# A change to a kernel

A Trainium2 kernel in Tile. Each change is traced through the code before it is run; then its result is given, and at the end why.

## The inputs

The reference program's inputs, by name, type and shape:

~~~text
x: float32 [2, 256, 64, 64]
L0_conv_gn_gamma: float32 [256]
L0_conv_gn_beta: float32 [256]
L0_conv_w_qkv: float32 [768, 256]
L0_conv_w_proj: float32 [256, 256]
L0_conv_b_proj: float32 [256]
L1_conv_W: float32 [256, 4]
L1_conv_b: float32 [256]
L2_conv_w1: float32 [64, 256]
L2_conv_bn1_g: float32 [64]
L2_conv_bn1_b: float32 [64]
L2_conv_bn1_m: float32 [64]
L2_conv_bn1_v: float32 [64]
L2_conv_woff: float32 [27, 64, 3, 3]
L2_conv_boff: float32 [27]
L2_conv_w2: float32 [64, 64, 3, 3]
L2_conv_dcn_b: float32 [64]
L2_conv_bn2_g: float32 [64]
L2_conv_bn2_b: float32 [64]
L2_conv_bn2_m: float32 [64]
L2_conv_bn2_v: float32 [64]
L2_conv_w3: float32 [256, 64]
L2_conv_bn3_g: float32 [256]
L2_conv_bn3_b: float32 [256]
L2_conv_bn3_m: float32 [256]
L2_conv_bn3_v: float32 [256]
L3_conv_gn1_g: float32 [256]
L3_conv_gn1_b: float32 [256]
L3_conv_dw1: float32 [256, 1, 7, 7]
L3_conv_pw1: float32 [18, 256, 1, 1]
L3_conv_pwb1: float32 [18]
L3_conv_w1: float32 [256, 256, 3, 3]
L3_conv_b1: float32 [256]
L3_conv_gn2_g: float32 [256]
L3_conv_gn2_b: float32 [256]
L3_conv_dw2: float32 [256, 1, 7, 7]
L3_conv_pw2: float32 [18, 256, 1, 1]
L3_conv_pwb2: float32 [18]
L3_conv_w2: float32 [256, 256, 3, 3]
L3_conv_b2: float32 [256]
~~~

## The kernel

This version passes the check below. Parts that the changes do not touch are left out, as marked.

~~~python
from collections import deque
from contextlib import ExitStack
import concourse.bass as bass
import concourse.tile as tile
from concourse import mybir
from concourse.bass_utils import run_bass_kernel_spmd
from concourse.masks import make_identity
F32 = mybir.dt.float32
BF16 = mybir.dt.bfloat16
I32 = mybir.dt.int32
AF = mybir.ActivationFunctionType
ALU = mybir.AluOpType
AX = mybir.AxisListType
PSUM = bass.MemoryType.PSUM
DRAM = bass.MemoryType.DRAM
P = 128
B, C, H, W = 2, 256, 64, 64
HW = H * W
NB = HW // 512
CM = 64
K2 = 9
EPS = 1e-5
DWK = 7
GH, GW = H + 1, W + 2
(V_GN0_G, V_GN0_B, V_BPROJ) = (0, 2, 4)
V_BNV, V_BNG, V_BNM, V_BNB = 6, 10, 14, 18
V_DCNB, V_BOFF, V_PWB = 22, 23, 24
V_GN_G, V_GN_B, V_CB = (26, 32), (28, 34), (30, 36)
V_COLS = 38
def interleave(main, side, part):
    n = 0
    for at, _ in enumerate(main):
        while n < 81 * (at + 1) / (72 * part):
            next(side, None)
            n += 1
    for _ in side:
        pass
class Net:
    def __init__(self, ctx, tc, a, out):
        self.tc, self.nc, self.a, self.out = tc, tc.nc, a, out
        nc = self.nc
        const = ctx.enter_context(tc.tile_pool(name="const", bufs=1))
        self.small = ctx.enter_context(tc.tile_pool(name="small", bufs=2))
        dram = ctx.enter_context(tc.tile_pool(name="dram", bufs=1, space=DRAM))
        self.ident = const.tile([P, P], F32, name="ident")
        make_identity(nc, self.ident)
        self.vec = const.tile([P, V_COLS], F32, name="vec")
        nc.sync.dma_start(self.vec, a["vec"])
        self.sel = const.tile([P, 32], F32, name="sel")
        nc.sync.dma_start(self.sel, a["sel"])
        self.shift = const.tile([P, DWK, 32], F32, name="shift")
        nc.sync.dma_start(self.shift, a["shift"])
        self.img2, self.img3, self.x2d = [], [], []
        self.xn_d, self.xa_d = [], []
        for b in range(B):
            self.img2.append(dram.tile([GH * GW, 2 * CM], F32, name=f"img2_{b}"))
            self.img3.append(dram.tile([GH * GW, 2 * C], F32, name=f"img3_{b}"))
            self.x2d.append(dram.tile([C, HW], F32, name=f"x2d_{b}"))
            self.xn_d.append(dram.tile([C, HW], F32, name=f"xn_{b}"))
            self.xa_d.append(dram.tile([C, HW], F32, name=f"xa_{b}"))
        self.share_d = [dram.tile([16, P], F32, name=f"share_d{n}") for n in range(2)]
        vec = self.vec
        self.bn_s = const.tile([P, 4], F32, name="bn_s")
        self.bn_t = const.tile([P, 4], F32, name="bn_t")
        rstd = self.rsqrt(vec[:, V_BNV : V_BNV + 4], 4)
        nc.vector.tensor_mul(self.bn_s, rstd, vec[:, V_BNG : V_BNG + 4])
        m = self.small.tile([P, 4], F32, name="bn_m")
        nc.vector.tensor_copy(m, vec[:, V_BNM : V_BNM + 4])
        nc.vector.tensor_sub(m[:, 1:2], m[:, 1:2], vec[:, V_DCNB : V_DCNB + 1])
        nc.vector.tensor_mul(m, m, self.bn_s)
        nc.vector.tensor_sub(self.bn_t, vec[:, V_BNB : V_BNB + 4], m)
    def zero_borders(self, zero):
        nc = self.nc
        for imgs, ch in ((self.img2, CM), (self.img3, C)):
            for img in imgs:
                v = img.rearrange("(y x) (s c) -> y x s c", x=GW, c=ch)
                nc.sync.dma_start(v[0, 1 : W + 1, 0, :], zero[:W, :ch])
                nc.sync.dma_start(v[GH - 1, 1 : W + 1, 1, :], zero[:W, :ch])
                flat = img.rearrange("(y x) f -> y x f", x=GW)
                nc.sync.dma_start(flat[:, 0, :], zero[:GH, : 2 * ch])
                nc.sync.dma_start(flat[:, GW - 1, :], zero[:GH, : 2 * ch])
    def rsqrt(self, v, n):
        nc = self.nc
        ve = self.small.tile([P, n], F32, name="rs_v")
        nc.vector.tensor_scalar_add(ve, v, EPS)
        s = self.small.tile([P, n], F32, name="rs_s")
        nc.scalar.activation(s, ve, AF.Sqrt)
        r = self.small.tile([P, n], F32, name="rs_r")
        nc.vector.reciprocal(r, s)
        t = self.small.tile([P, n], F32, name="rs_t")
# ... lines 91 to 95 left out
    def norm_stats(self):
        return self.small.tile([P, 2, NB, self.nc.vector.BN_STATS_DIM], F32, name="gn_stats")
    def norm_scale(self, stats, mask, g_col, b_col, ps):
        nc, small, vec = self.nc, self.small, self.vec
        mv = small.tile([P, 2, nc.vector.BN_AGGR_DIM], F32, name="gn_mv")
        for cb in range(2):
            nc.vector.bn_aggr(mv[:, cb, :], stats[:, cb].rearrange("p i s -> p (i s)"))
        mean = small.tile([P, 2], F32, name="gn_mean")
        pm = ps([P, 2])
        nc.tensor.matmul(pm, lhsT=mask, rhs=mv[:, :, 0], start=True, stop=True)
        nc.vector.tensor_copy(mean, pm)
        e = small.tile([P, 2], F32, name="gn_e")
# ... lines 108 to 110 left out
        pv = ps([P, 2])
        nc.tensor.matmul(pv, lhsT=mask, rhs=e, start=True, stop=True)
        rstd = self.rsqrt(pv, 2)
        sc = small.tile([P, 2], F32, name="gn_sc")
        nc.vector.tensor_mul(sc, rstd, vec[:, g_col : g_col + 2])
        sh = small.tile([P, 2], F32, name="gn_sh")
# ... lines 117 to 136 left out
    def attention(self, bott):
        tc, nc, a = self.tc, self.nc, self.a
        with ExitStack() as ctx:
            wp = ctx.enter_context(tc.tile_pool(name="att_w", bufs=1))
            work = ctx.enter_context(tc.tile_pool(name="att_work", bufs=2))
            one = ctx.enter_context(tc.tile_pool(name="att_one", bufs=1))
            xp = ctx.enter_context(tc.tile_pool(name="att_x", bufs=4))
            qp = ctx.enter_context(tc.tile_pool(name="att_q", bufs=2))
            kp = ctx.enter_context(tc.tile_pool(name="att_k", bufs=5))
            vp = ctx.enter_context(tc.tile_pool(name="att_v", bufs=6))
            ep = ctx.enter_context(tc.tile_pool(name="att_e", bufs=4))
            etp = ctx.enter_context(tc.tile_pool(name="att_et", bufs=2))
            bt = bott.pools(ctx)
            psc = ctx.enter_context(tc.tile_pool(name="att_sc", bufs=2, space=PSUM))
            ptp = ctx.enter_context(tc.tile_pool(name="att_tt", bufs=2, space=PSUM))
            pav = ctx.enter_context(tc.tile_pool(name="att_av", bufs=1, space=PSUM))
            pms = ctx.enter_context(tc.tile_pool(name="att_pm", bufs=1, space=PSUM))
# ... lines 154 to 159 left out
            def ps(shape):
                return pms.tile(shape, F32, name="pm")
            def rows(t):
                return t.rearrange("(cb p) n -> p cb n", p=P)
            def block(src, i, pool=xp, name="xb"):
                t = pool.tile([P, 2, 512], F32, name=name)
                nc.sync.dma_start(t, rows(src)[:, :, 512 * i : 512 * i + 512])
                return t
            first = [block(a["x"][0], i) for i in range(4)]
            wqkv = wp.tile([P, 2, 3 * C], F32, name="wqkv")
            nc.sync.dma_start(wqkv, a["wqkv"])
            gmask = wp.tile([P, P], F32, name="gmask")
            nc.sync.dma_start(gmask, a["gmask"][:, 0, :])
            wproj = wp.tile([P, 2, C], F32, name="wproj")
            nc.sync.dma_start(wproj, a["wproj"])
            wpos = wp.tile([5, C], F32, name="wpos")
            nc.sync.dma_start(wpos, a["wpos"])
            zero = ep.tile([P, 2, 512], F32, name="e")
            nc.gpsimd.memset(zero, 0.0)
            self.zero_borders(zero.rearrange("p u n -> p (u n)"))
            halves = [slice(0, 64), slice(64, 128)]
            units = [(b, hp) for b in range(B) for hp in range(2)]
            q, k, v = {}, {}, {}
            def stats_of(b, blocks):
                stats = self.norm_stats()
                for i, t in enumerate(blocks):
                    for cb in range(2):
                        nc.vector.bn_stats(stats[:, cb, i, :], t[:, cb, :])
                    yield
                yield self.norm_scale(stats, gmask, V_GN0_G, V_GN0_B, ps)
            def normalize(b, i, coef):
                t = block(a["x"][b], i)
                for cb in range(2):
                    nc.scalar.activation(
                        t[:, cb, :], t[:, cb, :], AF.Identity,
                        scale=coef[0][:, cb : cb + 1], bias=coef[1][:, cb : cb + 1],
                    )
                nc.sync.dma_start(rows(self.xn_d[b])[:, :, 512 * i : 512 * i + 512], t)
                return t
            def prepare(b):
                for coef in stats_of(b, (block(a["x"][b], i) for i in range(NB))):
                    yield True
                for i in range(NB):
                    normalize(b, i, coef)
                    yield True
            def make_q(u, i, x, dst):
                hp = units[u][1]
                for cb in range(2):
                    nc.tensor.matmul(
                        dst, lhsT=wqkv[:, cb, hp * P : hp * P + P], rhs=x[:, cb, :],
                        start=(cb == 0), stop=(cb == 1),
                    )
                t, s = (qp.tile([P, 512], F32, name=n) for n in ("q", "qs"))
                nc.scalar.mul(t, dst, 64**-0.5)
                for j in range(2):
                    nc.sync.dma_start(s[halves[j], :], t[halves[1 - j], :])
                q[u, i] = (t, s)
            def keys(u, h, x, dst):
                at = C + units[u][1] * P + 64 * h
                for cb in range(2):
                    for j in range(2):
                        nc.tensor.matmul(
                            dst[halves[j], :],
                            lhsT=wqkv[:, cb, at : at + 64],
                            rhs=x[j][:, cb, :],
                            start=(cb == 0),
                            stop=(cb == 1),
                        )
            def values(u, x, dst):
                at = 2 * C + units[u][1] * P
                for n in range(4):
                    for cb in range(2):
                        nc.tensor.matmul(
                            dst[:, n * P : (n + 1) * P],
                            lhsT=x[:, cb, n * P : (n + 1) * P],
                            rhs=wqkv[:, cb, at : at + P],
                            start=(cb == 0),
                            stop=(cb == 1),
                        )
            def tiles(t):
                return t.rearrange("p (t c) -> p t c", c=P)
            def begin():
# ... lines 242 to 245 left out
                for c in range(4):
# ... lines 247 to 249 left out
                    pk = psc.tile([P, 2, 512], F32, name="sc")
                    k[0].append(kp.tile([P, 2, 512], F32, name="k"))
# ... lines 252 to 254 left out
                    pv = psc.tile([P, 2, 512], F32, name="sc")
                    v[0].append(vp.tile([P, 8, P], F32, name="v"))
# ... lines 257 to 262 left out
            def due(at, f):
                own.setdefault(at, deque()).append(f)
            def plan_unit(u):
                n0 = u * per_unit
                x = {}
                def load(key, i, b):
                    x.setdefault(key, []).append(block(self.xn_d[b], i))
                b = units[u][0]
                for i in range(1, NB):
# ... lines 272 to 281 left out
                def key(c, h):
                    if h == 0:
                        k.setdefault(u + 1, []).append(kp.tile([P, 2, 512], F32, name="k"))
                    pk = ps([P, 512])
                    keys(u + 1, h, x[c], pk)
                    nc.scalar.copy(k[u + 1][c][:, h, :], pk)
                def value(c, j):
                    if j == 0:
                        v.setdefault(u + 1, []).append(vp.tile([P, 8, P], F32, name="v"))
                    pv = ps([P, 512])
                    values(u + 1, x[c][j], pv)
                    nc.scalar.copy(v[u + 1][c][:, 4 * j : 4 * j + 4, :], tiles(pv))
# ... lines 294 to 299 left out
            class Block:
                def __init__(self, u, i):
                    self.u, self.i = u, i
                    self.low = work.tile([P, 4, 4], F32, name="low")
                    self.sum = work.tile([P, 4, 4], F32, name="sum")
                    at = u * per_unit + 16 * i
                    due(at + 15, self.compare)
                    due(at + 16, self.weights)
                    due(at + 18, self.spread)
                    due(at + 22, self.combine)
                    if i % 2:
                        due(at + 19, self.fetch)
                        due(at + 27, lambda: self.project(0))
                        due(at + 28, lambda: self.project(1))
                        if units[u][1] == 1:
                            due(at + 30, self.second_layer)
                def product(self, c, av):
                    if c == 0:
                        self.o = one.tile([P, 4, 256], F32, name="o")
                    nc.vector.tensor_copy(self.o[:, c, :], av)
                def compare(self):
                    low = one.tile([P, 4], F32, name="lowest")
                    nc.vector.tensor_reduce(low, self.low, AX.X, ALU.min)
                    self.w = work.tile([P, 4, 4], F32, name="w")
                    nc.vector.tensor_tensor(
                        self.w, low.unsqueeze(2).to_broadcast([P, 4, 4]), self.low, ALU.subtract
                    )
                    nc.scalar.activation(self.w, self.w, AF.Exp)
                def weights(self):
                    w = self.w
                    nc.vector.tensor_mul(self.sum, self.sum, w)
                    total = one.tile([P, 4], F32, name="total")
                    nc.vector.tensor_reduce(total, self.sum, AX.X, ALU.add)
                    nc.vector.reciprocal(total, total)
                    self.share = work.tile([P, 2, 4, 2], F32, name="share")
# ... lines 335 to 341 left out
                def spread(self):
                    pt = ps([P, 512])[:16, :P]
                    nc.tensor.transpose(pt, self.share.rearrange("p h c t -> p (h c t)"), self.ident)
                    t = one.tile([16, P], F32, name="shares")
                    nc.vector.tensor_copy(t, pt)
                    d = self.share_d[self.i % 2]
                    nc.sync.dma_start(d, t)
                    self.f = one.tile([P, 4, 256], F32, name="f")
                    for h in range(2):
                        src = d[8 * h : 8 * h + 8].rearrange("(c t) q -> c (t q)", t=2)
                        nc.sync.dma_start(
                            self.f[halves[h]], src.unsqueeze(0).to_broadcast([64, 4, 256])
                        )
                def combine(self):
                    o = self.o
                    nc.gpsimd.tensor_mul(o, o, self.f)
                    nc.gpsimd.tensor_add(o[:, 0:2], o[:, 0:2], o[:, 2:4])
                    if self.i % 2 == 0:
                        Block.avs = one.tile([P, 512], F32, name="avs")
                    self.av = Block.avs
                    half = 256 * (self.i % 2)
                    nc.gpsimd.tensor_add(self.av[:, half : half + 256], o[:, 0], o[:, 1])
                def fetch(self):
                    b, hp = units[self.u]
                    i = self.i // 2
                    self.res = block((self.xn_d, self.xa_d)[hp][b], i, one, "res")
                    if hp == 0:
                        self.pos = one.tile([5, 2, C], F32, name="pos")
                        nc.sync.dma_start(self.pos, a["pos"][:, 2 * i : 2 * i + 2, :])
                def project(self, ob):
# ... lines 372 to 374 left out
                    pp = ps([P, 512])
                    nc.tensor.matmul(
                        pp, lhsT=wproj[:, hp, oc], rhs=self.av, start=True, stop=(hp == 1)
                    )
                    res = self.res[:, ob, :]
                    if hp == 0:
                        for n in range(2):
                            nc.tensor.matmul(
                                pp[:, n * C : (n + 1) * C],
                                lhsT=self.pos[:, n, oc],
                                rhs=wpos,
                                start=False,
                                stop=(n == 1),
                            )
                        nc.vector.scalar_tensor_tensor(
                            res, pp, self.vec[:, V_BPROJ + ob : V_BPROJ + ob + 1], res,
                            ALU.add, ALU.add,
                        )
                    else:
                        nc.vector.tensor_add(res, res, pp)
                    if ob == 1:
                        nc.sync.dma_start(
                            rows(self.xa_d[b])[:, :, 512 * i : 512 * i + 512], self.res
                        )
                def second_layer(self):
                    bott.first(units[self.u][0], self.i // 2, self.res, bt, ps)
            Block.share_d, Block.xn_d, Block.xa_d = self.share_d, self.xn_d, self.xa_d
            Block.ident, Block.vec = self.ident, self.vec
            blocks = {}
            def parts(n):
                u, r = divmod(n, per_unit)
                return u, r // 16, r % 16 // 4, r % 4 // 2, r % 2
            def scores(n):
                u, i, c, t, h = parts(n)
                if n % 16 == 0:
                    blocks[n // 16] = Block(u, i)
                s = psc.tile([P, 2, 512], F32, name="sc")
                at = 256 * (i % 2) + P * t
                for j in range(2):
                    nc.tensor.matmul(
                        s[:, j, :],
                        lhsT=q[u, i // 2][int(h != j)][halves[j], at : at + P],
                        rhs=k[u][c][halves[j], h, :],
                        start=True,
                        stop=True,
                    )
                s = s.rearrange("p j n -> p (j n)")
                low = blocks[n // 16].low[:, 2 * t + h, c : c + 1]
                nc.vector.tensor_reduce(low, s, AX.X, ALU.max, negate=True)
                return s
            def exponentials(n, s):
                u, i, c, t, h = parts(n)
                e = ep.tile([P, 2, 512], F32, name="e")
                blk, g = blocks[n // 16], 2 * t + h
                nc.scalar.activation(
                    e.rearrange("p j n -> p (j n)"), s, AF.Exp,
                    bias=blk.low[:, g, c : c + 1], accum_out=blk.sum[:, g, c : c + 1],
                )
                return e
            def turn(e):
                out = []
                for j in range(2):
                    pt = ptp.tile([P, 4, P], F32, name="tt")
                    for m in range(4):
                        nc.tensor.transpose(pt[:, m, :], e[:, j, m * P : (m + 1) * P], self.ident)
                    out.append(pt)
                return out
            def keep(n, pts):
                u, i, c, t, h = parts(n)
                if n % 4 == 0:
                    ets[n // 4] = etp.tile([P, 8, 2, 256], F32, name="et")
                for j, pt in enumerate(pts):
                    dst = ets[n // 4][:, 4 * j : 4 * j + 4, h, P * t : P * t + P]
                    if j and u < 2:
                        nc.vector.tensor_copy(dst, pt)
                    else:
                        nc.scalar.copy(dst, pt)
            def attend(n):
                j, part = divmod(n, 4)
                u, i, c, _, _ = parts(4 * j)
                if part == 0:
                    now["av"] = pav.tile([P, 256], F32, name="av")
                for m in (2 * part, 2 * part + 1):
                    for h in range(2):
                        nc.tensor.matmul(
                            now["av"][halves[h], :],
                            lhsT=v[u][c][:, m, halves[h]],
                            rhs=ets[j][:, m, h, :],
                            start=(m == 0),
                            stop=(m == 7),
                        )
                if part == 3:
                    blocks[j // 4].product(c, now["av"])
                    del ets[j]
            ets, now = {}, {}
            back = []
            def background(count):
                for g in list(back):
                    while count:
                        r = next(g, None)
                        if r is None:
                            back.remove(g)
                            break
                        if not r:
                            break
                        count -= 1
            begin()
            pts, e = {}, {}
            for n in range(2):
                e[n] = exponentials(n, scores(n))
            n = 0
            while n < last + 4 or back or any(own.values()):
                u, d = divmod(n, per_unit)
                if d == 0 and u < len(units):
                    plan_unit(u)
                    if u == 0:
                        back.append(prepare(1))
                    if u == 1:
                        back.append(bott.before(0, bt, ps))
                    if u == 2:
                        back.append(bott.conv(0, bt, ps))
                    if u == 3:
                        back.insert(0, bott.before(1, bt, ps))
                def small(at):
                    steps = own.pop(at, ())
                    for f in steps:
                        f()
                    if not steps and u > 1:
                        background(1)
                if n - 1 in pts:
                    keep(n - 1, pts.pop(n - 1))
                ahead = [(m, scores(m)) for m in (n + 2, n + 3) if m < last]
                small(n)
                for m in range(2):
                    if n < last:
                        pts[n + m] = turn(e.pop(n + m))
                    if ahead:
                        at, sc = ahead.pop(0)
                        e[at] = exponentials(at, sc)
                    if m == 0:
# ... lines 515 to 523 left out
    def corners(self, i, pt, mask, base, idx, w4, pool):
        nc = self.nc
        p = pool.tile([P, 4, K2, 2], F32, name="pos")
        off = pt[:, :, 0 : 2 * K2].rearrange("p j (k t) -> p j k t", t=2)
        nc.vector.tensor_tensor(p, off, base[:, 4 * i : 4 * i + 4], ALU.add)
        if mask:
            mk = pool.tile([P, 4, K2], F32, name="mask")
# ... lines 531 to 536 left out
        whole = pool.tile([P, 4, K2, 2], I32, name="whole")
        nc.vector.tensor_copy(whole, p)
        f = pool.tile([P, 4, K2, 2], F32, name="floor")
        nc.vector.tensor_copy(f, whole)
        g = pool.tile([P, 4, K2, 2], F32, name="above")
# ... lines 542 to 544 left out
        w = pool.tile([P, 2, 4, K2, 2], F32, name="wt")
        nc.vector.tensor_tensor(w[:, 1], p, f, ALU.subtract)
        nc.vector.tensor_scalar(w[:, 0], w[:, 1], -1.0, 1.0, ALU.mult, ALU.add)
        at = pool.tile([P, 4, K2], F32, name="at")
# ... lines 549 to 559 left out
    def offsets(self, i, srcs, wt, bias, base, idx, w4, pool, ods, pdw, ps):
        nc, half, size = self.nc, DWK // 2, DWK
        m = size * 2 * K2
        pd = pdw.tile([P, 512], F32, name="pd")
        order = [half] + [t for t in range(size) if t != half]
        n = 0
        for s, src in enumerate(srcs):
            for t in order:
                y = 8 * i + t - half
                r0, r1 = max(0, -y), min(8, H - y)
                nc.tensor.matmul(
                    pd[:m, r0 * W : r1 * W],
                    lhsT=wt(s, t),
# ... lines 573 to 579 left out
        wide = ods[i % 2]
        nc.scalar.copy(wide[:m, :, half : half + W], pd[:m].rearrange("p (r w) -> p r w", w=W))
        pz = ps([P, 512])
        sums = pz.rearrange("p (r w) -> p r w", w=W)
        for t in range(size):
            g = t % 4
            nc.tensor.matmul(
                sums[32 * g : 32 * g + 32],
                lhsT=self.shift[:m, t, :],
# ... lines 589 to 593 left out
        od = pool.tile([P, 512], F32, name="od")
        nc.scalar.activation(od, pz, AF.Identity, bias=bias)
        pt = ps([P, 4, 32])
        for j in range(4):
            nc.tensor.matmul(
                pt[:, j, :], lhsT=od[:, j * P : (j + 1) * P], rhs=self.sel, start=True, stop=True
            )
        yield
        yield from self.corners(i, pt, False, base, idx[:, i], w4[:, i], pool)
    def gather(self, dst, img, idx):
        self.nc.gpsimd.indirect_dma_start(
            out=dst,
            out_offset=None,
            in_=img,
            in_offset=bass.IndirectOffsetOnAxis(ap=idx, axis=0),
        )
    def weigh(self, dst, four, w, ch):
        nc = self.nc
        nc.scalar.mul(dst, four[:, 0:ch], w[:, 0:1])
        for c in range(1, 4):
            nc.vector.scalar_tensor_tensor(
                dst, four[:, c * ch : (c + 1) * ch], w[:, c : c + 1], dst, ALU.mult, ALU.add
            )
    def sample_conv(self, img, idx, w4, wc, pools, finish):
        nc = self.nc
        gp, sp, tp, ptp, pop = pools
        outs = {}
        def products(i, k, st):
            if k == 0:
                outs[i] = pop.tile([P, 2, 512], F32, name="out")
            for c in range(2):
                for ob in range(2):
                    nc.tensor.matmul(
                        outs[i][:, ob, :],
                        lhsT=wc[k][:, c, ob * P : ob * P + P],
                        rhs=st[:, c, :],
                        start=(k == 0 and c == 0),
                        stop=(k == K2 - 1 and c == 1),
                    )
            if k == K2 - 1:
                finish(i, outs.pop(i))
        def evacuate(pt):
            st = tp.tile([P, 2, 512], F32, name="st")
            nc.scalar.copy(st, pt)
            return st
        before = None
        for i in range(NB):
            for k in range(K2):
                sampled = []
                for j in range(4):
                    s = sp.tile([P, C], F32, name="smp")
                    four = gp.tile([P, 4 * C], F32, name="four")
                    self.gather(four, img, idx[:, i, j, k : k + 1])
                    self.weigh(s, four, w4[:, i, j, k, :], C)
                    sampled.append(s)
                if before is not None:
                    st = evacuate(before[2])
                pt = ptp.tile([P, 2, 512], F32, name="pt")
                for c in range(2):
                    for j in range(4):
                        nc.tensor.transpose(
                            pt[:, c, j * P : (j + 1) * P],
                            sampled[j][:, c * P : c * P + P],
                            self.ident,
                        )
                if before is not None:
                    products(*before[:2], st)
                before = (i, k, pt)
                yield
        products(*before[:2], evacuate(before[2]))
        yield
    class Bottleneck:
        GROUPS = [(0, 1), (2, 3), (4, 5), (6, 7), (8,)]
        AHEAD = 4
        CORNERS = 11
        def __init__(self, ctx, net):
            self.net = net
            nc, a, tc = net.nc, net.a, net.tc
            wp = ctx.enter_context(tc.tile_pool(name="bt_w", bufs=1))
            self.corner = ctx.enter_context(tc.tile_pool(name="bt_c", bufs=self.CORNERS))
            self.idx, self.w4 = {}, {}
            self.h, self.blocks, self.done = {}, [0] * B, set()
            self.w1 = wp.tile([P, 2, CM], F32, name="w1")
            nc.sync.dma_start(self.w1, a["bw1"])
            self.woff = wp.tile([CM, K2, 32], F32, name="woff")
            nc.sync.dma_start(self.woff, a["woff"])
            self.w2 = wp.tile([P, 5, CM], F32, name="w2")
            nc.sync.dma_start(
                self.w2[:, 0:4, :], a["bw2"][0:512].rearrange("(c p) o -> p c o", p=P)
            )
            nc.sync.dma_start(self.w2[0:64, 4, :], a["bw2"][512:576])
            self.w3 = wp.tile([CM, C], F32, name="w3")
            nc.sync.dma_start(self.w3, a["bw3"])
            self.base = wp.tile([P, HW // P, K2, 2], F32, name="base")
            nc.sync.dma_start(self.base, a["base"])
            self.boff = wp.tile([P, 1], F32, name="boff")
            nc.vector.memset(self.boff, 0.0)
            nc.vector.tensor_copy(self.boff[32:64], net.vec[0:32, V_BOFF : V_BOFF + 1])
            self.od = wp.tile([P, 512], F32, name="bod")
            nc.gpsimd.memset(self.od, 0.0)
        def pools(self, ctx):
            tc = self.net.tc
            return {
                n: ctx.enter_context(tc.tile_pool(name=f"bt_{n}", bufs=bufs))
                for n, bufs in (("g", 5), ("s", 8), ("t", 6), ("h", 3), ("x", 2), ("work", 1))
            }
        def block(self, pool, src, i):
            t = pool.tile([P, 2, 512], F32, name="bx")
            self.net.nc.sync.dma_start(
                t, src.rearrange("(cb p) n -> p cb n", p=P)[:, :, 512 * i : 512 * i + 512]
            )
            return t
        def first(self, b, i, x, pools, ps):
            net, nc, h = self.net, self.net.nc, self.h
            s, t = net.bn_s, net.bn_t
            def rows(i):
                if (b, i) not in h:
                    h[b, i] = pools["h"].tile([CM, 10 * W], F32, name="h")
                return h[b, i]
            pc = ps([P, 512])
            for cb in range(2):
                nc.tensor.matmul(
                    pc[:CM], lhsT=self.w1[:, cb, :], rhs=x[:, cb, :],
                    start=(cb == 0), stop=(cb == 1),
                )
            where = [(rows(i), 1, 0, 8)]
            if i > 0:
                where.append((rows(i - 1), 9, 0, 1))
            if i < NB - 1:
                where.append((rows(i + 1), 0, 7, 1))
            for dst, r, r0, n in where:
                nc.scalar.activation(
                    dst[:, r * W : (r + n) * W], pc[:CM, r0 * W : (r0 + n) * W], AF.Relu,
                    scale=s[:CM, 0:1], bias=t[:CM, 0:1],
                )
            self.blocks[b] = i + 1
        def before(self, b, pools, ps):
            net, nc = self.net, self.net.nc
            work, h = pools["work"], self.h
            img = net.img2[b].rearrange("(y x) (s c) -> y x s c", x=GW, c=CM)
            def image(i):
                pt = ps([P, 4, CM])
                for j in range(4):
                    nc.tensor.transpose(
                        pt[:, j, :], h[b, i][:, W + j * P : W + j * P + P], net.ident[:CM, :CM]
                    )
                t = work.tile([P, 4, CM], F32, name="imgt")
                nc.vector.tensor_copy(t, pt)
                for r in range(2):
                    for s in range(2):
                        y0 = 8 * i + r + 1 - s
                        dst = img[y0 : y0 + 7 : 2, 1 : W + 1, s, :].rearrange("j x c -> x j c")
                        nc.sync.dma_start(dst, t[64 * r : 64 * r + 64, :, :])
            def offsets(i):
                pd = ps([P, 512])
                src = h.pop((b, i))
                for n, t in enumerate((1, 0, 2)):
                    y = 8 * i + t - 1
                    r0, r1 = max(0, -y), min(8, H - y)
                    nc.tensor.matmul(
                        pd[:96, r0 * W : r1 * W],
                        lhsT=self.woff[:, 3 * t : 3 * t + 3, :].rearrange("p t o -> p (t o)"),
# ... lines 756 to 772 left out
                for j in range(4):
                    nc.tensor.matmul(
                        pt[:, j, :], lhsT=self.od[:96, j * P : (j + 1) * P], rhs=net.sel[:96],
                        start=True, stop=True,
                    )
                idx = self.idx[b, i] = self.corner.tile([P, 4, K2], I32, name="bidx")
                w4 = self.w4[b, i] = self.corner.tile([P, 4, K2, 4], F32, name="bw4")
                for _ in net.corners(i, pt, True, self.base, idx, w4, work):
                    yield "any"
            for i in range(NB):
# ... lines 783 to 790 left out
        def conv(self, b, pools, ps):
# ... lines 792 to 794 left out
            for i in range(NB):
                for g in range(5):
                    for j in range(4) if g < 4 else (0, 2):
                        steps.append((i, g, (j,) if g < 4 else (j, j + 1)))
            fours = {}
            def gather(n):
                if n < len(steps):
                    i, g, js = steps[n]
                    fours[n] = pools["g"].tile([P, 2, 4, CM], F32, name="bfour")
                    for m, (j, k) in enumerate((j, k) for j in js for k in self.GROUPS[g]):
                        net.gather(fours[n][:, m].rearrange("p s c -> p (s c)"), net.img2[b], self.idx[b, i][:, j, k : k + 1])
            def weigh(n):
                i, g, js = steps[n]
                four, ks = fours.pop(n), self.GROUPS[g]
                w = self.w4[b, i]
                w = w[:, js[0], ks[0] : ks[0] + 2, :] if g < 4 else w[:, js[0] : js[0] + 2, ks[0], :]
                nc.vector.tensor_tensor(
                    four, four, w.unsqueeze(3).to_broadcast([P, 2, 4, CM]), ALU.mult
                )
                return four
            def add(n, four, sampled):
                i, g, js = steps[n]
                sm = pools["s"].tile([P, 2, CM], F32, name="bsmp")
                nc.vector.tensor_reduce(sm, four.rearrange("p n c f -> p n f c"), AX.X, ALU.add)
                if g < 4:
                    sampled.append(sm.rearrange("p n f -> p (n f)"))
                else:
                    sampled.extend(sm[:, m, :] for m in range(2))
            def transpose(g, sampled):
                n = CM * len(self.GROUPS[g])
                pt = ps([P, 512])
                for j, sm in enumerate(sampled):
                    nc.tensor.transpose(pt[:n, j * P : (j + 1) * P], sm[:, :n], net.ident)
                st = pools["t"].tile([P, 512], F32, name="bst")
                nc.scalar.copy(st[:n], pt[:n])
                return st
            def second(sts):
                out = ps([P, 512])
                for g, st in enumerate(sts):
                    n = CM * len(self.GROUPS[g])
                    nc.tensor.matmul(
                        out[:CM], lhsT=self.w2[:n, g, :], rhs=st[:n], start=(g == 0), stop=(g == 4)
                    )
                h2 = pools["t"].tile([P, 512], F32, name="bst")[:CM]
                nc.scalar.activation(h2, out[:CM], AF.Relu, scale=s[:CM, 1:2], bias=t[:CM, 1:2])
                return h2
            def third(ob, h2, x):
                pc = ps([P, 512])
                nc.tensor.matmul(
                    pc, lhsT=self.w3[:, ob * P : ob * P + P], rhs=h2, start=True, stop=True
                )
                xs = x[:, ob, :]
                nc.vector.scalar_tensor_tensor(
                    xs, pc, s[:, 2 + ob : 3 + ob], xs, ALU.mult, ALU.add
                )
                nc.vector.tensor_scalar(xs, xs, t[:, 2 + ob : 3 + ob], 0.0, ALU.add, ALU.max)
            while b not in self.done:
                yield False
            for n in range(self.AHEAD):
                gather(n)
                yield "a"
            sampled, sts, last = [], [], deque()
            for n, (i, g, js) in enumerate(steps):
                gather(n + self.AHEAD)
                if g == 0 and js == (0,):
                    x = self.block(pools["x"], net.xa_d[b], i)
                four = weigh(n)
                yield "b"
                add(n, four, sampled)
                if last:
                    last.popleft()()
                yield "a"
                if js[-1] < 3:
                    continue
                last.append(lambda g=g, sm=sampled: sts.append(transpose(g, sm)))
                sampled = []
                if g == 4:
                    def finish(i=i, x=x):
                        h2 = second(sts)
                        sts.clear()
                        yield "any"
                        for ob in range(2):
                            third(ob, h2, x)
                            if ob == 1:
                                nc.sync.dma_start(
                                    net.x2d[b].rearrange("(cb p) n -> p cb n", p=P)[
                                        :, :, 512 * i : 512 * i + 512
                                    ],
                                    x,
                                )
                            yield "ba"[ob]
                    last.popleft()()
                    del self.idx[b, i]
                    yield "any"
                    yield from finish()
    def deform(self, bott):
        tc, nc, a = self.tc, self.nc, self.a
        with ExitStack() as ctx:
            wp = ctx.enter_context(tc.tile_pool(name="df_w", bufs=1))
            work = ctx.enter_context(tc.tile_pool(name="df_work", bufs=2))
            gp = ctx.enter_context(tc.tile_pool(name="df_g", bufs=9))
            sp = ctx.enter_context(tc.tile_pool(name="df_s", bufs=8))
            tp = ctx.enter_context(tc.tile_pool(name="df_t", bufs=2))
            pmisc = ctx.enter_context(tc.tile_pool(name="df_pm", bufs=1, space=PSUM))
            pdw = ctx.enter_context(tc.tile_pool(name="df_pd", bufs=1, space=PSUM))
            ptp = ctx.enter_context(tc.tile_pool(name="df_pt", bufs=2, space=PSUM))
            pop = ctx.enter_context(tc.tile_pool(name="df_po", bufs=1, space=PSUM))
            T = DWK * DWK
            def ps(shape):
                return pmisc.tile(shape, F32, name="pm")
            x = {}
            def load(b, pool):
                x[b] = pool.tile([P, 2, HW], F32, name=f"x{b}")
                src = self.x2d[b].rearrange("(cb p) n -> p cb n", p=P)
                for i in range(4):
                    cols = slice(1024 * i, 1024 * i + 1024)
                    nc.sync.dma_start(x[b][:, :, cols], src[:, :, cols])
            load(0, wp)
            ods = [wp.tile([P, 8, W + DWK - 1], F32, name=f"wide{n}") for n in range(2)]
            for t in ods:
                nc.gpsimd.memset(t, 0.0)
            gmask = wp.tile([P, P], F32, name="gmask")
            nc.sync.dma_start(gmask, a["gmask"][:, 1, :])
            base = bott.base
            idx = [wp.tile([P, NB, 4, K2], I32, name=f"didx{b}") for b in range(B)]
            w4 = [wp.tile([P, NB, 4, K2, 4], F32, name=f"dw4{b}") for b in range(B)]
            def offset_weights(l):
                dw = wp.tile([P, 2, T], F32, name="dw")
                nc.sync.dma_start(dw, a["dw"][l])
                pw = wp.tile([P, 2, 2 * K2], F32, name="pw")
                nc.sync.dma_start(pw, a["pw"][l])
                wf = wp.tile([P, 2, T, 2 * K2], F32, name="wf")
                for cb in range(2):
                    nc.vector.tensor_tensor(
                        wf[:, cb],
                        dw[:, cb].unsqueeze(2).to_broadcast([P, T, 2 * K2]),
                        pw[:, cb].unsqueeze(1).to_broadcast([P, T, 2 * K2]),
                        ALU.mult,
                    )
                return wf
            def conv_weights(l):
                src = a["dcw"][l].rearrange("(c p) o -> p c o", p=P)
                wc = []
                for k in range(K2):
                    wc.append(wp.tile([P, 2, C], F32, name=f"wc{k}"))
                    nc.sync.dma_start(wc[k], src[:, 2 * k : 2 * k + 2, :])
                return wc
            def write_image(b):
                v = self.img3[b].rearrange("(y x) (s c) -> y x s c", x=GW, c=C)
                for i in range(NB):
                    t = work.tile([P, 4, C], F32, name="imgt")
                    for g in range(2):
                        pt = ps([P, 2, C])
                        for j in range(2):
                            px = (4 * i + g * 2 + j) * P
                            for cb in range(2):
                                nc.tensor.transpose(
                                    pt[:, j, cb * P : cb * P + P],
                                    x[b][:, cb, px : px + P],
                                    self.ident,
                                )
                        nc.vector.tensor_copy(t[:, g * 2 : g * 2 + 2, :], pt)
                        yield
                    for r in range(2):
                        for s in range(2):
                            y0 = 8 * i + r + 1 - s
                            dst = v[y0 : y0 + 7 : 2, 1 : W + 1, s, :].rearrange("j x c -> x j c")
                            nc.sync.dma_start(dst, t[64 * r : 64 * r + 64, :, :])
            def before(b, l, wf):
                self.group_norm(x[b], gmask, V_GN_G[l], V_GN_B[l], AF.Relu, ps)
                yield
                yield from write_image(b)
                for i in range(NB):
                    yield from self.offsets(
                        i,
                        [x[b][:, cb, :] for cb in range(2)],
                        lambda s, row: wf[:, s, DWK * row : DWK * row + DWK, :].rearrange(
                            "p t o -> p (t o)"
                        ),
                        self.vec[:, V_PWB + l : V_PWB + l + 1],
                        base, idx[b], w4[b], work, ods, pdw, ps,
                    )
            def finish(b, l, i, out):
                cols = slice(512 * i, 512 * i + 512)
                for ob in range(2):
                    bias = self.vec[:, V_CB[l] + ob : V_CB[l] + ob + 1]
                    if l == 0:
                        nc.scalar.activation(
                            x[b][:, ob, cols], out[:, ob, :], AF.Identity, bias=bias
                        )
                    else:
                        rows = slice(ob * P, ob * P + P)
                        res = work.tile([P, 512], F32, name="res")
                        nc.sync.dma_start(res, self.x2d[b][rows, cols])
                        nc.vector.scalar_tensor_tensor(
                            res, out[:, ob, :], bias, res, ALU.add, ALU.add
                        )
                        nc.sync.dma_start(self.out[b, rows, cols], res)
            def conv(b, l, wc):
                return self.sample_conv(
                    self.img3[b], idx[b], w4[b], wc, (gp, sp, tp, ptp, pop),
                    lambda i, out: finish(b, l, i, out),
                )
            wf, wc = offset_weights(0), conv_weights(0)
            first = conv(0, 0, wc)
            with ExitStack() as inner:
                second = bott.conv(1, bott.pools(inner), ps)
                for _ in before(0, 0, wf):
                    next(second, None)
                    next(second, None)
                for n, _ in enumerate(second):
                    if n % 8 == 7:
                        next(first, None)
            load(1, ctx.enter_context(tc.tile_pool(name="df_x1", bufs=1)))
            interleave(first, before(1, 0, wf), 0.6)
            wf = offset_weights(1)
            interleave(conv(1, 0, wc), before(0, 1, wf), 0.93)
            wc = conv_weights(1)
            interleave(conv(0, 1, wc), before(1, 1, wf), 0.93)
            for _ in conv(1, 1, wc):
                pass
    def run(self):
        with ExitStack() as ctx:
            bott = self.Bottleneck(ctx, self)
            self.attention(bott)
            self.deform(bott)
def _layout(i):
    import numpy as np
    def cols(v):
        v = np.asarray(v).reshape(-1)
        n = (v.size + P - 1) // P
        out = np.zeros((n, P), v.dtype)
        out.reshape(-1)[: v.size] = v
        return out.T
    vec = ["L0_conv_gn_gamma", "L0_conv_gn_beta", "L0_conv_b_proj"]
    for s in ("v", "g", "m", "b"):
        vec += [f"L2_conv_bn{n}_{s}" for n in (1, 2, 3)]
    vec += ["L2_conv_dcn_b", "L2_conv_boff", "L3_conv_pwb1", "L3_conv_pwb2"]
    for n in (1, 2):
        vec += [f"L3_conv_gn{n}_g", f"L3_conv_gn{n}_b", f"L3_conv_b{n}"]
    def blocks(w):
        return w.reshape(2, P, -1).transpose(1, 0, 2)
    def padded(w):
        out = np.zeros((*w.shape[:-1], 32), w.dtype)
        out[..., : w.shape[-1]] = w
        return out
    def taps(w):
        return w.reshape(w.shape[0], w.shape[1], -1).transpose(2, 1, 0).reshape(-1, w.shape[0])
    arrays = {
        "x": i["x"].reshape(B, C, HW),
        "vec": np.concatenate([cols(i[n]) for n in vec], 1),
        "wqkv": blocks(i["L0_conv_w_qkv"].T),
        "wproj": blocks(i["L0_conv_w_proj"].T),
        "wpos": np.concatenate([i["L1_conv_W"].T, i["L1_conv_b"][None]], 0),
        "bw1": blocks(i["L2_conv_w1"].T),
        "woff": padded(i["L2_conv_woff"].reshape(27, CM, K2).transpose(1, 2, 0)),
        "bw2": taps(i["L2_conv_w2"]),
        "bw3": i["L2_conv_w3"].T,
# ... lines 1053 to 1058 left out
    one = np.arange(P)
# ... lines 1060 to 1062 left out
    row = one[:, None, None] - 2 * K2 * np.arange(DWK)[None, :, None]
# ... lines 1064 to 1074 left out
    at = np.arange(C)[None, :] * 16 + np.arange(16)[:, None]
# ... lines 1076 to 1080 left out
def kernel(**inputs):
# ... lines 1082 to 1085 left out
    aps = {
        n[3:]: nc.dram_tensor(n, v.shape, mybir.dt.from_np(v.dtype), kind="ExternalInput").ap()
        for n, v in arrays.items()
    }
    out = nc.dram_tensor("out", (B, C, HW), F32, kind="ExternalOutput").ap()
# ... lines 1091 to 1095 left out
~~~

## The check

Each version is built for the chip and then run in the instruction-level simulator with its race detector on. The run must end, and the outputs must be finite and agree with the reference within bounds. A version can fail by a data race, a semaphore race, a deadlock, NaN or inf, wrong values, a read of memory that it has not written, or a refusal by the build. The simulator fills memory that was never written with NaN and refuses most reads of bytes that still belong to an earlier tile. Tile gives a tile its slot at its first write; tiles of one tag take their slots in the order in which the code first writes them, while other ready work may be reordered; a deadlock over slots is found when the kernel is built. The race detector takes semaphore waits and drains, with what follows from them, as order. Queue order serves between TensorE's matmuls and transposes, except in the row-tile case below; on another engine it does not order a compute instruction's write after an earlier compute instruction's read, whatever the distance. It also counts as data races, when nothing orders them, two engines on one PSUM bank and 32-partition quadrant, reads included; two matmuls from different row tiles of one tiling mode into one bank and quadrant; and two Pool instructions in which different Q7 cores both read or both write the same 16 partitions, the cores being counted from each operand's start partition. A wait on an engine's compute instruction covers its earlier compute instructions. Most reads of SBUF or PSUM bytes last written under another tensor's name are refused, padding included.

## Change 1, to the kernel above

~~~diff
--- before.py
+++ after.py
@@ -432,19 +432,22 @@
                 )
                 return e
             def turn(e):
-                out = []
-                for j in range(2):
-                    pt = ptp.tile([P, 4, P], F32, name="tt")
-                    for m in range(4):
-                        nc.tensor.transpose(pt[:, m, :], e[:, j, m * P : (m + 1) * P], self.ident)
-                    out.append(pt)
+                out = [ptp.tile([P, 8, 64], F32, name="tt") for _ in range(2)]
+                for m in range(8):
+                    for half, pt in zip(halves, out):
+                        nc.tensor.transpose(
+                            pt[:, m, :],
+                            e[half, m // 4, m % 4 * P : m % 4 * P + P],
+                            self.ident[half, half],
+                        )
                 return out
             def keep(n, pts):
                 u, i, c, t, h = parts(n)
                 if n % 4 == 0:
                     ets[n // 4] = etp.tile([P, 8, 2, 256], F32, name="et")
                 for j, pt in enumerate(pts):
-                    dst = ets[n // 4][:, 4 * j : 4 * j + 4, h, P * t : P * t + P]
+                    at = P * t + 64 * j
+                    dst = ets[n // 4][:, :, h, at : at + 64]
                     if j and u < 2:
                         nc.vector.tensor_copy(dst, pt)
                     else:
@@ -664,7 +667,6 @@
         yield
     class Bottleneck:
         GROUPS = [(0, 1), (2, 3), (4, 5), (6, 7), (8,)]
-        AHEAD = 4
         CORNERS = 11
         def __init__(self, ctx, net):
             self.net = net
@@ -691,11 +693,12 @@
             nc.vector.tensor_copy(self.boff[32:64], net.vec[0:32, V_BOFF : V_BOFF + 1])
             self.od = wp.tile([P, 512], F32, name="bod")
             nc.gpsimd.memset(self.od, 0.0)
-        def pools(self, ctx):
+        def pools(self, ctx, gathers=5):
+            self.ahead = gathers - 1
             tc = self.net.tc
             return {
                 n: ctx.enter_context(tc.tile_pool(name=f"bt_{n}", bufs=bufs))
-                for n, bufs in (("g", 5), ("s", 8), ("t", 6), ("h", 3), ("x", 2), ("work", 1))
+                for n, bufs in (("g", gathers), ("s", 8), ("t", 6), ("h", 3), ("x", 2), ("work", 1))
             }
         def block(self, pool, src, i):
             t = pool.tile([P, 2, 512], F32, name="bx")
@@ -850,12 +853,13 @@
                 nc.vector.tensor_scalar(xs, xs, t[:, 2 + ob : 3 + ob], 0.0, ALU.add, ALU.max)
             while b not in self.done:
                 yield False
-            for n in range(self.AHEAD):
+            ahead = self.ahead
+            for n in range(ahead):
                 gather(n)
                 yield "a"
             sampled, sts, last = [], [], deque()
             for n, (i, g, js) in enumerate(steps):
-                gather(n + self.AHEAD)
+                gather(n + ahead)
                 if g == 0 and js == (0,):
                     x = self.block(pools["x"], net.xa_d[b], i)
                 four = weigh(n)
@@ -998,7 +1002,7 @@
             wf, wc = offset_weights(0), conv_weights(0)
             first = conv(0, 0, wc)
             with ExitStack() as inner:
-                second = bott.conv(1, bott.pools(inner), ps)
+                second = bott.conv(1, bott.pools(inner, 9), ps)
                 for _ in before(0, 0, wf):
                     next(second, None)
                     next(second, None)
~~~

### Trace

1. Hunks, in order.
 - `turn`: two `tt` tiles reshaped from [P,4,P] to [P,8,64]. Sixteen transposes with K=64 per call instead of eight with K=128, alternating `halves` and `self.ident[half, half]`.
 - `keep`: destination in `et` becomes `[:, :, h, at : at + 64]`, with `at = P*t + 64*j`.
 - `AHEAD` is removed from the class.
 - `pools` takes `gathers=5`, sets `self.ahead = gathers - 1`, and sizes `bt_g` with it.
 - `conv` reads `ahead = self.ahead` after its wait loop; both uses of `AHEAD` become `ahead`.
 - `deform` calls `bott.pools(inner, 9)`.

2. Indices of `turn`. Here `e` is [P,2,512] with queries on partitions, and keys on j and n. For m=0: `e[half, 0, 0:128]`; m=3: `e[half, 0, 384:512]`; m=4: `e[half, 1, 0:128]`; m=7: `e[half, 1, 384:512]`. Each is [64,128], so `out = in.T @ identity` is [128,64], the shape of `pt[:, m, :]`. The old key block number was 4*j+m; the new m is that same number. `self.ident[64:128, 64:128]` is a 64×64 identity block, written by `make_identity`. Both operands start on partition 64, so row tile 64 is legal. `scores` already runs K=64 matmuls on `halves[1]`, and `image` already transposes K=64 inputs.

3. Indices of `keep`. pt[j] holds queries 64j..64j+63, for all eight key blocks. For t=0 the columns are 0..63 and 64..127; for t=1 they are 128..191 and 192..255. The old run was P*t..P*t+127, so the union is identical. `dst` is [P,8,64] with step 512, matching `pt`. Four calls (t, h) times two copies fill all of `et` before `attend` reads `ets[j][:, m, h, :]`. Values are unchanged.

4. Do two row tiles meet in one PSUM bank? `pt` is 8*64*4 = 2048 bytes, exactly one bank, and `ptp` has bufs=2, so the two live tiles hold two banks. Row tile 0 writes only `out[0]`, row tile 64 only `out[1]`, and the interleaving therefore alternates banks. The Trainium skill's PSUM page forbids different row tiles in one bank at the same time and allows different banks. The total is psc 4, ptp 2, pav 1, pms 1 = 8 banks, as before.

5. Could the next call's `out[0]` land in the slot last used by `out[1]`, with queue order not covering the change of row tile? The slot frees only after its copy in `keep`. That copy waited for the m=7 transpose of that tile, which covers the earlier ones, and the new tile's m=0 transpose waits for that copy. So the two row tiles are ordered through the ACT or DVE copy, whichever slot is taken. Later transposes into the tile come from the same row tile, in queue order.

6. Written bits: each transpose starts a group and nothing accumulates in `tt`. Clearing the bank's bits leaves earlier columns' data, so packing eight transposes in one bank is sound.

7. ACT copying `out[0]` and DVE copying `out[1]` for u<2: different banks, so no collision. Their `et` bytes are disjoint 64-column runs. PE reads of `e` by both row tiles are only reads; the next ACT write into that `e` slot waits for the last PE reader.

8. Does taking both `tt` slots at once make a slot cycle? Previously `out[1]` was first written after four transposes; now it follows one. Both slots of call n+1 need the two copies of `keep(n)`, which depend on transposes of n and on an `et` slot, never on turn n+1. The place of the second `keep` lies in lines left out; the old code also needed both slots inside one call, so the set of needed releases is the same and the new order adds no edge from a copy back to a later transpose.

9. Lookahead state. `attention` calls `bott.pools(ctx)`, giving ahead = 4. `conv(0)` starts there and copies it into a local. The main loop runs until `back` is empty, so conv(0) ends before `deform` calls `pools(inner, 9)`, giving ahead = 8 before conv(1)'s first `next`. `AHEAD` has no printed reader left.

10. Slots of `bfour`. There are 18 steps per block, 144 in all. Prologue: gathers 0..7 take 8 slots. n=0: gather(8) takes the ninth, then weigh(0) and add(0) release slot 0. n=1: gather(9) takes that one. At n=70: live 70..78, nine. n=136: gather(144) is skipped by `if n < len(steps)`. `bufs` = ahead+1 holds throughout. For `idx[1, i]`, gathers run ahead of `del self.idx[b, i]`, so a deleted entry is never needed; all entries exist since `done` holds 1 before conv passes its loop.

11. Yield counts: conv(1) gives four more "a" yields. `first` moves on every eighth yield of `second`, at most one step more or less, and only after `before(0, 0, wf)` has ended. `interleave` copes with any remainder.

12. SBUF in `deform`, bytes per partition, padded to 32.
 - const: 512+160+128+896+32+32 = 1760.
 - small, two bufs of printed tags: 2*(384+10*32) = 1408.
 - bt_w: 512+1152+1280+1024+2304+32+2048 = 8352.
 - bt_c: 11*(160+576) = 8096.
 - df_w: 32768+4480+512+2304+9216+416+160+7072+18432 = 75360.
 - df_work: 2*(4096+2048+2048+4*288+576+160) = 20160.
 - df_g 36864, df_s 8192, df_t 8192.
 - inner: g 9*2048 = 18432, s 4096, t 12288, x 8192 = 43008; `h` and `work` get no tile here.
 - Sum: 168384+43008 = 211392. The Trainium skill's SBUF page gives about 208 KiB usable, so about 1400 bytes are left. Parts of `corners`, `rsqrt`, `norm_scale` and `group_norm` are left out and could hold further small tags; a [P,4,K2] tile would cost 320 and a [P,4,K2,2] tile 576. The printed lines fit.

13. After `inner` closes, `df_x1` takes 32768 where 43008 stood, so the later phase has room.

14. Engine order in `deform`: gather(n+8) on Pool waits for add(n-9+8), that is the DVE reduce of step n-1, issued earlier. Gathers of `first` depend on their own `four` slots, freed by `weigh`. No edge points forward in the program.

15. Weighing. The riskiest new access is row tile 64's transposes beside row tile 0's; it is closed by `out = [ptp.tile([P, 8, 64], ...) for _ in range(2)]`, which gives each row tile its own bank. The remaining doubt is the space sum, about 1400 bytes from the limit with some tags unseen. The forecast is that the version passes, with a build refusal for space as the next likeliest result.

Verdict before the run: it passes the check (chance of passing: 82 in 100).

### Result

The version passed the check. It also gave the right result on a Trainium2 chip.

## Why change 1 passed

A near version failed with a data race:

~~~text
PsumBankConflict: PSUM bank conflict (core 0): PE WRITE(tt_464) and the earlier PE WRITE(tt_464) both use PSUM bank 4, partitions 0-31, and nothing orders them: the earlier instruction is PE instruction #109 and engine PE is only synchronized with PE instructions through #104. PSUM collision: two Tensor Engine matmuls from different row tiles (stationary operands at SBUF partitions 0 and 64, tiling mode 64x128) write the same PSUM bank quadrant (partitions 0-127 and 0-127) without ordering. The PE array runs different row tiles of one tiling mode concurrently; on trn2 this is NRT error 1004 (PSUM_COLLISION) at 4 or more fp32 columns per matmul and silently wrong sums at 1-2 columns.
[cut]
~~~

From that version to this one:

~~~diff
--- before.py
+++ after.py
@@ -433,14 +433,12 @@
                 return e
             def turn(e):
-                out = [ptp.tile([P, 4, P], F32, name="tt") for _ in range(2)]
-                for m in range(4):
-                    for n in range(2):
-                        for j in range(2):
-                            half = halves[n ^ j]
-                            nc.tensor.transpose(
-                                out[j][:, m, half],
-                                e[half, j, m * P : (m + 1) * P],
-                                self.ident[half, half],
-                            )
+                out = [ptp.tile([P, 8, 64], F32, name="tt") for _ in range(2)]
+                for m in range(8):
+                    for half, pt in zip(halves, out):
+                        nc.tensor.transpose(
+                            pt[:, m, :],
+                            e[half, m // 4, m % 4 * P : m % 4 * P + P],
+                            self.ident[half, half],
+                        )
                 return out
             def keep(n, pts):
@@ -449,5 +447,6 @@
                     ets[n // 4] = etp.tile([P, 8, 2, 256], F32, name="et")
                 for j, pt in enumerate(pts):
-                    dst = ets[n // 4][:, 4 * j : 4 * j + 4, h, P * t : P * t + P]
+                    at = P * t + 64 * j
+                    dst = ets[n // 4][:, :, h, at : at + 64]
                     if j and u < 2:
                         nc.vector.tensor_copy(dst, pt)
~~~

The change could most easily have broken at the row tiles. Each transpose now contracts 64 partitions, so `e[half, ...]` with `self.ident[half, half]` runs on row tile 0 or 64.

The PSUM page and the message give the same rule: different row tiles may not write one bank and quadrant at the same time, and queue order between TensorE instructions does not cover that case.

`for half, pt in zip(halves, out)` keeps it. `out[0]` takes only row tile 0 and `out[1]` only row tile 64. Each tile is 8 * 64 * 4 = 2048 bytes, one whole bank. A slot is reused only after the copy in `keep` has read it, and that copy orders the change of row tile. `at = P * t + 64 * j` then puts both query halves back in place.

The near version wrote `out[j][:, m, half]` with `half = halves[n ^ j]`. For m = 0, `out[0]` took row tile 0 at n = 0 and row tile 64 at n = 1, with only a transpose into `out[1]` between them. The message reports this on `tt_464`: stationary operands at partitions 0 and 64, unordered. It does not say which two transposes; likely such a pair within one tile. The near version on a chip: not run.

The trace in hindsight. Step 4 decided it, with step 5 for the reuse of a slot. The sums recount: 144 steps, nine live `bfour` slots, 168384 + 43008 = 211392 bytes, about 1400 under the limit.

Step 12 left unseen tags in `corners`, `rsqrt`, `norm_scale` and `group_norm` open; the pass settles that the build finds room, not their sizes. Step 8 rested partly on the left-out place of the second `keep`, and step 10 on left-out lines of `before` for the filling of `done`; the pass shows no slot cycle and no missing entry. The chip run adds a right result for the two row tiles side by side.

To carry over. When a TensorE transpose or matmul is split into row tiles of one tiling mode, check that each PSUM bank and quadrant receives only one row tile until a wait or an explicit drain orders the next use; disjoint columns of the bank are not enough.
